# Setup of the split node ids, clearing of the running results, and how the one-hot builders read ids in both edge sweeps

A Trainium2 kernel in raw Bass, reviewed for correctness before it was run.

## The reference

~~~python
import numpy as np
import jax
import jax.numpy as jnp
def _softmax(x, axis=-1):
    return jax.nn.softmax(x, axis=axis)
def _gelu(x):
    return jax.nn.gelu(x, approximate=True)
def _silu(x):
    return jax.nn.silu(x)
def _sigmoid(x):
    return jax.nn.sigmoid(x)
def _layernorm(x, axis=-1, eps=1e-05):
    m = jnp.mean(x, axis=axis, keepdims=True)
    v = jnp.var(x, axis=axis, keepdims=True)
    return (x - m) / jnp.sqrt(v + eps)
def _scatter_add(tgt, idx, src, axis=0):
    return tgt.at[idx].add(src)
def _segment_sum(src, seg, n):
    return jax.ops.segment_sum(src, seg, n)
kernel_name = 'mk_gnn_preln_d1_gnn_r8_4d08a3'
def setup_inputs(seed: int=0):
    np.random.seed(seed)
    _w = jnp.asarray
    def _rec_inputs():
        import jax
        import jax.numpy as jnp
        _gk = jax.random.key(seed)
        x = -0.000202 + 1 * jax.random.normal(jax.random.fold_in(_gk, 1), (12500, 64), jnp.float32)
        src = jax.random.randint(jax.random.fold_in(_gk, 2), (400000,), 0, 12500, jnp.int32)
        dst = jax.random.randint(jax.random.fold_in(_gk, 3), (400000,), 0, 12500, jnp.int32)
        _o = jnp.argsort(dst, stable=True)
        src = src[_o]
        dst = dst[_o]
        edge_attr_32 = -5.16925e-05 + 1.00005 * jax.random.normal(jax.random.fold_in(_gk, 12), (400000, 32), jnp.float32)
        return (x, src, dst, edge_attr_32)
    x, src, dst, edge_attr_32 = _rec_inputs()
    def _L0_gnn_setup():
        import jax, jax.numpy as jnp
        import numpy as np
        N_NODES = 12500
        N_EDGES = 400000
        EDGE_OUT = 32
        HID = 128
        NODE_OUT = 64
        N_GRAPHS = 16
        key = jax.random.key(seed)
        ks = jax.random.split(key, 9)
        x = jax.random.normal(ks[0], (N_NODES, 64), dtype=jnp.float32)
        edge_index = jax.random.randint(ks[1], (2, N_EDGES), 0, N_NODES, dtype=jnp.int64)
        edge_attr = jax.random.normal(ks[2], (N_EDGES, EDGE_OUT), dtype=jnp.float32)
        u = jax.random.normal(ks[3], (N_GRAPHS, 1), dtype=jnp.float32)
        batch = jnp.sort(jax.random.randint(ks[4], (N_NODES,), 0, N_GRAPHS, dtype=jnp.int64))
        d_in = 3 * EDGE_OUT + 1
        W1 = jax.random.normal(ks[5], (d_in, HID), dtype=jnp.float32) / np.sqrt(d_in)
        b1 = jnp.zeros((HID,), dtype=jnp.float32)
        W2 = jax.random.normal(ks[6], (HID, NODE_OUT), dtype=jnp.float32) / np.sqrt(HID)
        b2 = jnp.zeros((NODE_OUT,), dtype=jnp.float32)
        return {'x': x, 'edge_index': edge_index, 'edge_attr': edge_attr, 'u': u, 'batch': batch, 'W1': W1, 'b1': b1, 'W2': W2, 'b2': b2}
    _L0_gnn_all = _L0_gnn_setup()
    _L0_gnn_in = {k: v for k, v in _L0_gnn_all.items() if k in ('u', 'W1', 'b1', 'W2', 'b2')}
    del _L0_gnn_all
    return {'x': x, 'src': src, 'dst': dst, 'edge_attr_32': edge_attr_32, 'L0_gnn_u': _L0_gnn_in['u'], 'L0_gnn_W1': _L0_gnn_in['W1'], 'L0_gnn_b1': _L0_gnn_in['b1'], 'L0_gnn_W2': _L0_gnn_in['W2'], 'L0_gnn_b2': _L0_gnn_in['b2']}
def reference(x, src, dst, edge_attr_32, L0_gnn_u, L0_gnn_W1, L0_gnn_b1, L0_gnn_W2, L0_gnn_b2):
    import jax
    import jax.numpy as jnp
    def _L0_gnn_ref(x, edge_index, edge_attr, u, batch, W1, b1, W2, b2):
        import jax, jax.numpy as jnp
        import numpy as np
        N_NODES = 12500
        N_EDGES = 400000
        EDGE_OUT = 32
        HID = 128
        NODE_OUT = 64
        N_GRAPHS = 16
        N = x.shape[0]
        row = edge_index[0]
        seg_sum = jax.ops.segment_sum(edge_attr, row, num_segments=N)
        seg_max = jax.ops.segment_max(edge_attr, row, num_segments=N)
        cnt = jax.ops.segment_sum(jnp.ones((edge_attr.shape[0], 1), edge_attr.dtype), row, num_segments=N)
        seg_mean = seg_sum / jnp.maximum(cnt, 1.0)
        seg_max = jnp.where(cnt > 0, seg_max, 0.0)
        h = jnp.concatenate([seg_sum, seg_max, seg_mean, u[batch]], axis=1)
        h = jax.nn.relu(h @ W1 + b1)
        return h @ W2 + b2
    edge_index = jnp.stack([src, dst])
    batch0 = jnp.zeros((12500,), jnp.int32)
    h = jnp.maximum(_layernorm(x, axis=-1), 0.0)
    x = x + _L0_gnn_ref(h, edge_index, edge_attr_32, L0_gnn_u, batch0, L0_gnn_W1, L0_gnn_b1, L0_gnn_W2, L0_gnn_b2)
    return x
_drawn_inputs = setup_inputs
def setup_inputs(seed=0):
    import zlib
    import numpy as np
    out = dict(_drawn_inputs(seed))
    spreads = {'L0_gnn_b1': (0.0, 0.289), 'L0_gnn_b2': (0.0, 0.1)}
    factors = {'L0_gnn_u': 3.002}
    for name, (base, spread) in spreads.items():
        noise = np.random.default_rng([zlib.crc32(name.encode()), seed]).standard_normal(out[name].shape)
        drawn = base * np.exp(spread * noise) if base else spread * noise
        out[name] = jnp.asarray(drawn.astype(out[name].dtype))
    for name, factor in factors.items():
        out[name] = (out[name] * factor).astype(out[name].dtype)
    return out
~~~

## The kernel before

This version passed the check below.

~~~python
from contextlib import ExitStack
import numpy as np
import concourse.bass as bass
from concourse import mybir
FP32 = mybir.dt.float32
BF16 = mybir.dt.bfloat16
I32 = mybir.dt.int32
ALU = mybir.AluOpType
ACT = mybir.ActivationFunctionType
AXIS_X = mybir.AxisListType.X
FLT_MAX = float(np.finfo(np.float32).max)
def build(nc, x, src, edge_attr, u, w1, b1, w2, b2, out, rows):
    P = 128
    EDGES, FEAT = edge_attr.shape
    NODES, NODE_OUT = x.shape
    HID = w1.shape[1]
    BLOCKS = -(-NODES // P)
    TILES = EDGES // P
    GROUP = 5
    GROUPS = 5
    CHUNK = GROUP * GROUPS
    CHUNKS = TILES // CHUNK
    assert EDGES == P * CHUNK * CHUNKS
    WINDOW = 64
    SLOTS = 7
    HALVES = BLOCKS // SLOTS
    ROUNDS = HALVES // 2
    assert ROUNDS * 2 * SLOTS == BLOCKS
    FOLD = 8
    LAG_FOLD = 3
    CAT = 3 * FEAT
    FULL_P = NODES // BLOCKS
    REST = NODES - FULL_P * BLOCKS
    BANK_COLS = 512
    src_view = src.rearrange("(p t) -> p t", p=P)
    edge_view = edge_attr.rearrange("(p t) f -> p (t f)", p=P)
    ctx = ExitStack()
    with ctx:
        def sb(name, shape, dt):
            return ctx.enter_context(nc.sbuf_tensor(name, shape, dt))
        def ps(name, shape, dt):
            return ctx.enter_context(nc.psum_tensor(name, shape, dt))
        def sem(name):
            return ctx.enter_context(nc.semaphore(name))
        iota_i = sb("iota_i", [P, P], I32)
        iota_b = sb("iota_b", [P, P], BF16)
        iota_f = sb("iota_f", [P, WINDOW], FP32)
        before_f = sb("before_f", [P, P], FP32)
        before_b = sb("before_b", [P, P], BF16)
        ident_f = sb("ident_f", [P, P], FP32)
        ident_b = sb("ident_b", [P, P], BF16)
        zeros_b = sb("zeros_b", [P, P], BF16)
        zeros_f = sb("zeros_f", [P, P], FP32)
        late = sb("late", [P, (2 + HALVES) * SLOTS * NODE_OUT], FP32)
        src_i = late[:, GROUPS * GROUP * P:GROUPS * GROUP * P + TILES].bitcast(I32)
        hot_block_tf = late[0:BLOCKS, 0:GROUPS * GROUP * P].rearrange("p (g m) -> p g m", g=GROUPS)
        run_sum = sb("run_sum", [P, SLOTS + BLOCKS, FEAT], FP32)
        run_max = sb("run_max", [P, SLOTS + BLOCKS, FEAT], FP32)
        owner = run_sum[:, :, :].rearrange("p b f -> p (b f)")[:, 0:TILES]
        block_of = run_max[:, :, :].rearrange("p b f -> p (b f)")[:, 0:TILES]
        x_sb = sb("x_sb", [P, (2 + HALVES) * SLOTS * NODE_OUT], FP32)
        ids_2 = x_sb[:, :].bitcast(BF16)
        owner_2 = ids_2[:, 0:2 * TILES].rearrange("p (t w) -> p t w", w=2)
        block_2 = ids_2[:, BLOCKS * NODE_OUT:BLOCKS * NODE_OUT + 2 * TILES].rearrange("p (t w) -> p t w", w=2)
        owner_c = sb("owner_c", [P, CHUNK, 2], BF16)
        block_c = sb("block_c", [P, CHUNK, 2], BF16)
        hot_block = sb("hot_block", [P, CHUNK, BLOCKS], BF16)
        hot_owner = sb("hot_owner", [P, CHUNK, P], BF16)
        window = sb("window", [P, SLOTS, WINDOW * FEAT], FP32)
        lent = window[:, :, :].rearrange("p s n -> p (s n)").bitcast(BF16)
        hot_block_t = lent[0:BLOCKS, 0:CHUNK * P].rearrange("p (g m) -> p g m", g=GROUPS)
        earlier = lent[:, CHUNK * P:2 * CHUNK * P].rearrange("p (g m) -> p g m", g=GROUPS)
        start_sb = sb("start_sb", [BLOCKS, GROUP, P], FP32)
        picked = sb("picked", [P, GROUP, P], BF16)
        position_f = sb("position_f", [P, CHUNK], FP32)
        position = sb("position", [P, CHUNK], I32)
        edges = sb("edges", [P, GROUPS, GROUP * FEAT], FP32)
        count = sb("count", [BLOCKS, P], FP32)
        cumul = sb("cumul", [BLOCKS, P], FP32)
        block_base = sb("block_base", [BLOCKS, 1], FP32)
        offset = sb("offset", [BLOCKS, P], FP32)
        count_t = sb("count_t", [P, BLOCKS], FP32)
        left_t = sb("left_t", [P, BLOCKS], FP32)
        next_t = sb("next_t", [P, BLOCKS + SLOTS], FP32)
        most_p = sb("most_p", [P, 1], FP32)
        most = sb("most", [1, 1], FP32)
        passes_i = sb("passes_i", [1, 1], I32)
        masked = sb("masked", [P, 2, WINDOW * FEAT], FP32)
        window_at = sb("window_at", [P, 2, SLOTS], I32)
        left_s = sb("left_s", [P, SLOTS], FP32)
        valid = sb("valid", [P, 2, SLOTS, WINDOW], FP32)
        sign = sb("sign", [P, SLOTS, WINDOW], FP32)
        bound = sb("bound", [P, SLOTS, WINDOW], FP32)
        part_sum = sb("part_sum", [P, 2, SLOTS, FEAT], FP32)
        part_max = sb("part_max", [P, 2, SLOTS, FEAT], FP32)
        divisor = sb("divisor", [P, BLOCKS], FP32)
        per_count = sb("per_count", [P, SLOTS + BLOCKS], FP32)
        nonempty = sb("nonempty", [P, SLOTS + BLOCKS], FP32)
        w1_sb = sb("w1_sb", [CAT, HID], FP32)
        w1_u = sb("w1_u", [HID, 1], FP32)
        b1_sb = sb("b1_sb", [HID, 1], FP32)
        u_sb = sb("u_sb", [HID, 1], FP32)
        bias1 = sb("bias1", [HID, 1], FP32)
        w2_sb = sb("w2_sb", [HID, NODE_OUT], FP32)
        b2_sb = sb("b2_sb", [P, NODE_OUT], FP32)
        cat = sb("cat", [P, SLOTS, CAT], FP32)
        cat_t = sb("cat_t", [CAT, SLOTS * P], FP32)
        hidden = sb("hidden", [HID, SLOTS * P], FP32)
        start_ps = ps("start_ps", [P, BANK_COLS], FP32)
        hot_t_ps = ps("hot_t_ps", [P, 2 * BANK_COLS], BF16)
        same_ps = ps("same_ps", [P, 2 * BANK_COLS], FP32)
        place_ps = ps("place_ps", [P, 3 * BANK_COLS], FP32)
        misc_ps = ps("misc_ps", [P, BANK_COLS], FP32)
        src_loaded = sem("src_loaded")
        weights_loaded = sem("weights_loaded")
        x_cleared = sem("x_cleared")
        x_loaded = sem("x_loaded")
        pad_written = sem("pad_written")
        const_made = sem("const_made")
        const_cast = sem("const_cast")
        split_done = sem("split_done")
        chunk_copied = sem("chunk_copied")
        count_hot = sem("count_hot")
        counted = sem("counted")
        offset_step = sem("offset_step")
        offset_pe = sem("offset_pe")
        passes_ready = sem("passes_ready")
        hot_ready = sem("hot_ready")
        hot_transposed = sem("hot_transposed")
        hot_copied = sem("hot_copied")
        hot_cast = sem("hot_cast")
        same_ready = sem("same_ready")
        earlier_ready = sem("earlier_ready")
        start_copied = sem("start_copied")
        start_moved = sem("start_moved")
        place_ready = sem("place_ready")
        picked_sum = sem("picked_sum")
        position_ready = sem("position_ready")
        edges_loaded = [sem(f"edges_loaded{k}") for k in range(GROUPS)]
        edges_sent = [sem(f"edges_sent{k}") for k in range(GROUPS)]
        group_begun = sem("group_begun")
        windows_placed = sem("windows_placed")
        window_loaded = [sem(f"window_loaded{s}") for s in range(SLOTS)]
        left_copied = sem("left_copied")
        valid_made = sem("valid_made")
        sign_made = sem("sign_made")
        bound_made = sem("bound_made")
        window_clipped = sem("window_clipped")
        max_taken = sem("max_taken")
        window_masked = sem("window_masked")
        window_summed = sem("window_summed")
        sum_folded = sem("sum_folded")
        pass_moved = sem("pass_moved")
        pass_begun = sem("pass_begun")
        mlp_prep = sem("mlp_prep")
        x_biased = sem("x_biased")
        half_added = sem("half_added")
        room_added = sem("room_added")
        cat_ready = sem("cat_ready")
        cat_transposed = sem("cat_transposed")
        cat_copied = sem("cat_copied")
        hidden_summed = sem("hidden_summed")
        hidden_ready = sem("hidden_ready")
        out_summed = sem("out_summed")
        out_added = sem("out_added")
        out_ready = sem("out_ready")
        out_written = sem("out_written")
        PLACE_BANK = [0, 1, 0, 1, 2]
        PLACE_USER = [3, 3, 2, 2, 5]
        COUNT_SPANS = [(0, CHUNK // 2), (CHUNK // 2, CHUNK)]
        LAG_TRANSPOSE, LAG_SAME, LAG_EARLIER, LAG_PLACE = 1, 2, 3, 4
        LAST_STEP = CHUNKS * GROUPS - 1 + LAG_PLACE
        HALF = 2 * P
        BANK_TILES = BANK_COLS // P
        sum_banks = [place_ps[:, k * BANK_COLS:k * BANK_COLS + FOLD * FEAT] for k in range(2)]
        SPANS = [(0, 4), (4, SLOTS)]
        cat_banks = [same_ps[0:CAT, k * BANK_COLS:(k + 1) * BANK_COLS] for k in range(2)]
        hid_banks = [place_ps[:, 2 * BANK_COLS:3 * BANK_COLS], start_ps[:, :]]
        def load_passes(eng):
            eng.wait_ge(passes_ready, 1)
            return eng.value_load(passes_i[0:1, 0:1], min_val=1, max_val=-(-EDGES // WINDOW))
        def has(n, lag):
            return not isinstance(n, int) or lag <= n < CHUNKS * GROUPS + lag
        def place_slot(j):
            return place_ps[:, PLACE_BANK[j] * BANK_COLS:PLACE_BANK[j] * BANK_COLS + P]
        block = ctx.enter_context(nc.Block())
        @block.sync
        def _(sp):
            sp.dma_start(src_i, src_view).then_inc(src_loaded, 16)
            sp.wait_ge(const_made, 3)
            sp.dma_start(rows[EDGES:EDGES + WINDOW, :].rearrange("(p r) f -> p (r f)", p=16),
                         zeros_f[0:16, :]).then_inc(pad_written, 16)
            sp.dma_start(w1_sb[:, :], w1[0:CAT, :]).then_inc(weights_loaded, 16)
            sp.dma_start(w1_u[:, :], w1[CAT, :].rearrange("(h o) -> h o", o=1)).then_inc(weights_loaded, 16)
            sp.dma_start(b1_sb[:, :], b1.rearrange("(h o) -> h o", o=1)).then_inc(weights_loaded, 16)
            sp.dma_start(u_sb[:, :], u[0:1, :].to_broadcast([HID, 1])).then_inc(weights_loaded, 16)
            sp.dma_start(w2_sb[:, :], w2[:, :]).then_inc(weights_loaded, 16)
            sp.dma_start(b2_sb[:, :], b2.rearrange("(o n) -> o n", o=1).to_broadcast([P, NODE_OUT]))\
                .then_inc(weights_loaded, 16)
            def load_group(c, k):
                at = (c * CHUNK + k * GROUP) * FEAT
                sp.dma_start(edges[:, k, :], edge_view[:, bass.ds(at, GROUP * FEAT)]).then_inc(edges_loaded[k], 16)
            for k in range(GROUPS):
                load_group(0, k)
            with sp.Fori(1, CHUNKS) as c:
                for k in range(GROUPS):
                    sp.wait_ge(edges_sent[k], c * (16 * GROUP))
                    load_group(c, k)
            sp.wait_ge(x_cleared, 1)
            X0 = 2 * SLOTS * NODE_OUT
            sp.dma_start(x_sb[0:FULL_P, X0:], x[0:FULL_P * BLOCKS, :].rearrange("(p b) n -> p (b n)", b=BLOCKS))\
                .then_inc(x_loaded, 16)
            sp.dma_start(x_sb[FULL_P:FULL_P + 1, X0:X0 + REST * NODE_OUT],
                         x[FULL_P * BLOCKS:NODES, :].rearrange("(p b) n -> p (b n)", b=REST)).then_inc(x_loaded, 16)
            sp.wait_ge(pad_written, 16)
            sp.wait_ge(out_ready, 1)
            sp.dma_start(out[0:FULL_P * BLOCKS, :].rearrange("(p b) n -> p (b n)", b=BLOCKS), late[0:FULL_P, X0:])\
                .then_inc(out_written, 16)
            sp.dma_start(out[FULL_P * BLOCKS:NODES, :].rearrange("(p b) n -> p (b n)", b=REST),
                         late[FULL_P:FULL_P + 1, X0:X0 + REST * NODE_OUT]).then_inc(out_written, 16)
            sp.wait_ge(out_written, 32)
        @block.gpsimd
        def _(pool):
            nc.gpsimd.memset(before_f[:, :], 1.0).then_inc(const_made, 1)
            nc.gpsimd.memset(ident_f[:, :], 0.0).then_inc(const_made, 1)
            nc.gpsimd.memset(zeros_f[:, :], 0.0).then_inc(const_made, 1)
            nc.gpsimd.iota(iota_i[:, :], pattern=[[1, P]], base=0, channel_multiplier=0).then_inc(const_made, 1)
            pool.wait_ge(const_made, 4)
            nc.gpsimd.affine_select(out=before_f[:, :], in_=before_f[:, :], compare_op=ALU.is_gt, fill=0.0,
                                    base=0, pattern=[[1, P]], channel_multiplier=-1).then_inc(const_made, 1)
            nc.gpsimd.affine_select(out=ident_f[:, :], in_=ident_f[:, :], compare_op=ALU.not_equal, fill=1.0,
                                    base=0, pattern=[[1, P]], channel_multiplier=-1).then_inc(const_made, 1)
            with pool.Fori(0, CHUNKS) as c:
                for k in range(GROUPS):
                    pool.wait_ge(position_ready, c * GROUPS + (k + 1))
                    pool.wait_ge(edges_loaded[k], c * 16 + 16)
                    pool.sem_inc(group_begun, 1)
                    for j in range(GROUP):
                        t = k * GROUP + j
                        nc.gpsimd.indirect_dma_start(
                            out=rows[:, :], out_offset=bass.IndirectOffsetOnAxis(ap=position[:, t:t + 1], axis=0),
                            in_=edges[:, k, j * FEAT:(j + 1) * FEAT], in_offset=None).then_inc(edges_sent[k], 16)
            for k in range(GROUPS):
                pool.wait_ge(edges_sent[k], CHUNKS * GROUP * 16)
            pool.wait_ge(pad_written, 16)
            passes = load_passes(pool)
            def gather(half, k):
                nc.gpsimd.indirect_dma_start(
                    out=window[:, k, :], out_offset=None, in_=rows[:, :],
                    in_offset=bass.IndirectOffsetOnAxis(ap=window_at[:, half, k:k + 1], axis=0))\
                    .then_inc(window_loaded[k], 16)
            pool.sem_inc(window_masked, 1)
            pool.wait_ge(windows_placed, 1)
            for s in range(SLOTS - 1):
                gather(0, s)
            with pool.Fori(0, passes * ROUNDS) as i:
                for h in range(2):
                    for s in range(SLOTS):
                        b = i * (2 * SLOTS) + (h * SLOTS + s)
                        k = (h * SLOTS + s) % 2
                        pool.wait_ge(window_summed, b + (LAG_FOLD - 1))
                        pool.wait_ge(window_clipped, b + 1)
                        nc.gpsimd.tensor_tensor(masked[:, k, :].rearrange("p (r f) -> p r f", f=FEAT),
                                                window[:, s, :].rearrange("p (r f) -> p r f", f=FEAT),
                                                valid[:, h, s, :].unsqueeze(2).to_broadcast([P, WINDOW, FEAT]),
                                                ALU.mult).then_inc(window_masked, 1)
                        pool.wait_ge(windows_placed, i * 2 + (h + (1 if s == 0 else 2)))
                        pool.wait_ge(window_masked, b + 1)
                        pool.wait_ge(max_taken, b + 1)
                        pool.sem_inc(group_begun, 1)
                        gather(h if s == 0 else 1 - h, (s - 1) % SLOTS)
            for s in range(SLOTS):
                pool.wait_ge(window_loaded[s], passes * (HALVES * 16) + (16 if s < SLOTS - 1 else 0))
        @block.tensor
        def _(pe):
            pe.wait_ge(const_cast, 4)
            nc.tensor.matmul(start_ps[0:BLOCKS, 0:P], zeros_b[:, 0:BLOCKS], zeros_b[:, :], start=True, stop=False)
            with pe.Fori(0, CHUNKS) as c:
                for k, (a, z) in enumerate(COUNT_SPANS):
                    pe.wait_ge(count_hot, c * 2 + (k + 1))
                    for t in range(a, z):
                        last = nc.tensor.matmul(start_ps[0:BLOCKS, 0:P], hot_block[:, t, :], hot_owner[:, t, :],
                                                start=False, stop=False)
                    last.then_inc(counted, 1)
            nc.tensor.matmul(start_ps[0:BLOCKS, 0:P], zeros_b[:, 0:BLOCKS], zeros_b[:, :], start=False, stop=True)\
                .then_inc(counted, 1)
            pe.wait_ge(offset_step, 2)
            nc.tensor.matmul(misc_ps[0:BLOCKS, 0:1], before_f[0:BLOCKS, 0:BLOCKS], cumul[:, P - 1:P],
                             start=True, stop=True).then_inc(offset_pe, 1)
            pe.wait_ge(offset_step, 4)
            nc.tensor.matmul(start_ps[0:BLOCKS, 0:P], ident_f[0:BLOCKS, 0:BLOCKS], offset[:, :],
                             start=True, stop=False, skip_group_check=True).then_inc(start_moved, 1)
            nc.tensor.transpose(misc_ps[:, 128:128 + BLOCKS], offset[:, :], ident_f[0:BLOCKS, 0:BLOCKS])
            nc.tensor.transpose(misc_ps[:, 256:256 + BLOCKS], count[:, :], ident_f[0:BLOCKS, 0:BLOCKS])\
                .then_inc(offset_pe, 1)
            pe.wait_ge(offset_step, 7)
            nc.tensor.transpose(misc_ps[0:1, 0:P], most_p[:, :], ident_f[:, :]).then_inc(offset_pe, 1)
            def transpose_tile(m, slot, j):
                if j == 0:
                    pe.wait_ge(hot_ready, m + 1)
                    if not isinstance(m, int) or m > 0:
                        pe.wait_ge(hot_copied, m)
                last = nc.tensor.transpose(hot_t_ps[0:BLOCKS, j * P:(j + 1) * P],
                                           hot_block[:, slot * GROUP + j, :], ident_b[:, :])
                if j == GROUP - 1:
                    last.then_inc(hot_transposed, 1)
            def match_tile(m, slot, j):
                if j == 0:
                    pe.wait_ge(hot_cast, m + 1)
                if j in (0, BANK_TILES) and (not isinstance(m, int) or m > 0):
                    pe.wait_ge(earlier_ready, m * 2 - (1 if j == 0 else 0))
                hot = hot_block_t[:, slot, j * P:(j + 1) * P]
                last = nc.tensor.matmul(same_ps[:, j * P:(j + 1) * P], hot, hot, start=True, stop=True)
                if j in (BANK_TILES - 1, GROUP - 1):
                    last.then_inc(same_ready, 1)
            def place_tile(m, slot, j):
                t = slot * GROUP + j
                if j == 0:
                    pe.wait_ge(earlier_ready, m * 2 + 2)
                pe.wait_ge(start_copied, m * GROUP + (j + 1))
                nc.tensor.matmul(start_ps[0:BLOCKS, 0:P], hot_block[:, t, :], hot_owner[:, t, :],
                                 start=False, stop=False, skip_group_check=True).then_inc(start_moved, 1)
                if not isinstance(m, int) or m * GROUP + j >= PLACE_USER[j]:
                    pe.wait_ge(picked_sum, m * GROUP + (j + 1 - PLACE_USER[j]))
                nc.tensor.matmul(place_slot(j), hot_block_tf[:, slot, j * P:(j + 1) * P], start_sb[:, j, :],
                                 start=True, stop=False)
                nc.tensor.matmul(place_slot(j), earlier[:, slot, j * P:(j + 1) * P], hot_owner[:, t, :],
                                 start=False, stop=True).then_inc(place_ready, 1)
            def step(n, g):
                fill = []
                if has(n, LAG_TRANSPOSE):
                    fill += [(transpose_tile, LAG_TRANSPOSE, j) for j in range(GROUP)]
                if has(n, LAG_SAME):
                    fill += [(match_tile, LAG_SAME, j) for j in range(GROUP)]
                for j in range(GROUP):
                    if has(n, LAG_PLACE):
                        place_tile(n - LAG_PLACE, (g - LAG_PLACE) % GROUPS, j)
                    for work, lag, k in fill[2 * j:2 * j + 2]:
                        work(n - lag, (g - lag) % GROUPS, k)
            for n in range(GROUPS):
                step(n, n)
            with pe.Fori(1, CHUNKS) as c:
                for g in range(GROUPS):
                    step(c * GROUPS + g, g)
            for n in range(CHUNKS * GROUPS, LAST_STEP + 1):
                step(n, n % GROUPS)
            passes = load_passes(pe)
            pe.wait_ge(mlp_prep, 4)
            for b in range(LAG_FOLD):
                if b == 2:
                    pe.wait_ge(sum_folded, 1)
                nc.tensor.matmul(sum_banks[(b + 1) % 2], zeros_b[:, :], hot_owner[:, 0:2, :], start=True, stop=True)\
                    .then_inc(window_summed, 1)
            nc.tensor.matmul(misc_ps[:, 0:SLOTS * NODE_OUT], zeros_b[:, :],
                             hot_owner[:, 0:4, 0:SLOTS * NODE_OUT // 4], start=True, stop=True)\
                .then_inc(out_summed, 1)
            def sum_window(b, k):
                pe.wait_ge(window_masked, b + 2)
                pe.wait_ge(sum_folded, b + (LAG_FOLD - 1))
                cols = FOLD * FEAT
                for r in range(WINDOW // FOLD):
                    last = nc.tensor.matmul(sum_banks[k], ident_f[:, :], masked[:, k, r * cols:(r + 1) * cols],
                                            start=(r == 0), stop=(r == WINDOW // FOLD - 1))
                last.then_inc(window_summed, 1)
            def transpose_cat(f):
                pe.wait_ge(cat_ready, f + 1)
                for n, (a, z) in enumerate(SPANS):
                    for s in range(a, z):
                        last = nc.tensor.transpose(cat_banks[n][:, (s - a) * P:(s - a + 1) * P], cat[:, s, :],
                                                   ident_f[:, :])
                    last.then_inc(cat_transposed, 1)
            def sum_hidden(f):
                for n, (a, z) in enumerate(SPANS):
                    pe.wait_ge(cat_copied, f * 2 + (n + 1))
                    nc.tensor.matmul(hid_banks[n][:, 0:(z - a) * P], w1_sb[:, :], cat_t[:, a * P:z * P],
                                     start=True, stop=True).then_inc(hidden_summed, 1)
            def sum_out(f):
                pe.wait_ge(out_added, f + 1)
                for n, (a, z) in enumerate(SPANS):
                    pe.wait_ge(hidden_ready, f * 2 + (n + 1))
                    for s in range(a, z):
                        last = nc.tensor.matmul(misc_ps[:, s * NODE_OUT:(s + 1) * NODE_OUT],
                                                hidden[:, s * P:(s + 1) * P], w2_sb[:, :], start=True, stop=True)
                last.then_inc(out_summed, 1)
            with pe.Fori(0, passes * ROUNDS) as i:
                for h in range(2):
                    for s in range(SLOTS):
                        sum_window(i * (2 * SLOTS) + (h * SLOTS + s), (h * SLOTS + s) % 2)
                        for at, work in ((2, transpose_cat), (3, sum_hidden), (4, sum_out)):
                            if s == at:
                                work(i * 2 + h)
            for work in (transpose_cat, sum_hidden, sum_out):
                work(passes * HALVES)
        @block.scalar
        def _(act):
            def copy_start(m, j):
                act.wait_ge(start_moved, m * GROUP + (j + 1))
                if not isinstance(m, int) or m > 0:
                    act.wait_ge(place_ready, m * GROUP + (j + 1 - GROUP))
                nc.scalar.activation(start_sb[:, j, :], start_ps[0:BLOCKS, 0:P], ACT.Copy).then_inc(start_copied, 1)
            def step(n, g):
                slot = (g - LAG_TRANSPOSE) % GROUPS
                for j in range(GROUP):
                    if has(n, LAG_PLACE):
                        copy_start(n - LAG_PLACE, j)
                    if j == 3 and has(n, LAG_TRANSPOSE):
                        act.wait_ge(hot_transposed, n - LAG_TRANSPOSE + 1)
                        nc.scalar.activation(hot_block_tf[:, slot, 0:HALF], hot_t_ps[0:BLOCKS, 0:HALF], ACT.Copy)
                if has(n, LAG_TRANSPOSE):
                    nc.scalar.activation(hot_block_tf[:, slot, HALF:], hot_t_ps[0:BLOCKS, HALF:GROUP * P], ACT.Copy)\
                        .then_inc(hot_copied, 1)
            for n in range(GROUPS):
                step(n, n)
            with act.Fori(1, CHUNKS) as c:
                for g in range(GROUPS):
                    step(c * GROUPS + g, g)
            for n in range(CHUNKS * GROUPS, LAST_STEP + 1):
                step(n, n % GROUPS)
            passes = load_passes(act)
            act.wait_ge(mlp_prep, 4)
            def mlp_half(f):
                for n, (a, z) in enumerate(SPANS):
                    act.wait_ge(cat_transposed, f * 2 + (n + 1))
                    nc.scalar.activation(cat_t[:, a * P:z * P], cat_banks[n][:, 0:(z - a) * P], ACT.Copy)\
                        .then_inc(cat_copied, 1)
                for n, (a, z) in enumerate(SPANS):
                    act.wait_ge(hidden_summed, f * 2 + (n + 1))
                    nc.scalar.activation(hidden[:, a * P:z * P], hid_banks[n][:, 0:(z - a) * P],
                                         ACT.Relu, bias=bias1[:, 0:1]).then_inc(hidden_ready, 1)
            with act.Fori(0, passes * HALVES) as f:
                mlp_half(f)
            mlp_half(passes * HALVES)
        @block.vector
        def _(dve):
            nc.vector.memset(zeros_b[:, :], 0.0).then_inc(const_cast, 1)
            dve.wait_ge(const_made, 6)
            nc.vector.tensor_copy(iota_b[:, :], iota_i[:, :])
            nc.vector.tensor_copy(iota_f[:, :], iota_i[:, 0:WINDOW]).then_inc(const_cast, 1)
            nc.vector.tensor_copy(before_b[:, :], before_f[:, :]).then_inc(const_cast, 1)
            nc.vector.tensor_copy(ident_b[:, :], ident_f[:, :]).then_inc(const_cast, 1)
            dve.wait_ge(src_loaded, 16)
            nc.vector.tensor_copy(block_of, src_i).then_inc(split_done, 1)
            dve.wait_ge(split_done, 1)
            nc.vector.tensor_scalar(src_i, block_of, -(BLOCKS - 1) / 2, 1.0 / BLOCKS, ALU.add, ALU.mult)\
                .then_inc(split_done, 1)
            dve.wait_ge(split_done, 2)
            nc.vector.tensor_copy(owner, src_i).then_inc(split_done, 1)
            dve.wait_ge(split_done, 3)
            nc.vector.scalar_tensor_tensor(block_of, owner, -float(BLOCKS), block_of,
                                           ALU.mult, ALU.add).then_inc(split_done, 1)
            dve.wait_ge(split_done, 4)
            nc.vector.tensor_copy(owner_2, owner.unsqueeze(2).to_broadcast([P, TILES, 2]))
            nc.vector.tensor_copy(block_2, block_of.unsqueeze(2).to_broadcast([P, TILES, 2]))\
                .then_inc(split_done, 1)
            dve.wait_ge(split_done, 5)
            dve.wait_ge(const_cast, 4)
            nc.vector.memset(run_sum[:, :, :], 0.0)
            nc.vector.memset(run_max[:, :, :], -FLT_MAX).then_inc(half_added, 1)
            def copy_chunk(c, copies):
                nc.vector.tensor_copy(owner_c[:, :, :], owner_2[:, bass.ds(c * CHUNK, CHUNK), :])
                nc.vector.tensor_copy(block_c[:, :, :], block_2[:, bass.ds(c * CHUNK, CHUNK), :])\
                    .then_inc(chunk_copied, 1)
                dve.wait_ge(chunk_copied, copies)
            def make_hot(hot, ids, values, a, z):
                pairs = values // 2
                return nc.vector.tensor_tensor(
                    hot[:, a:z, :].rearrange("p t (v w) -> p t v w", w=2),
                    ids[:, a:z, :].unsqueeze(2).to_broadcast([P, z - a, pairs, 2]),
                    iota_b[:, 0:values].rearrange("p (v w) -> p v w", w=2).unsqueeze(1)
                    .to_broadcast([P, z - a, pairs, 2]), ALU.is_equal)
            def count_chunk(c):
                for k, (a, z) in enumerate(COUNT_SPANS):
                    if not isinstance(c, int):
                        dve.wait_ge(counted, c * 2 + (k - 1))
                    make_hot(hot_block, block_c, BLOCKS, a, z)
                    make_hot(hot_owner, owner_c, P, a, z).then_inc(count_hot, 1)
            copy_chunk(0, 1)
            count_chunk(0)
            with dve.Fori(1, CHUNKS) as c:
                dve.wait_ge(count_hot, c * 2)
                copy_chunk(c, c + 1)
                count_chunk(c)
            dve.wait_ge(counted, CHUNKS * 2 + 1)
            nc.vector.tensor_copy(count[:, :], start_ps[0:BLOCKS, 0:P]).then_inc(offset_step, 1)
            dve.wait_ge(offset_step, 1)
            nc.vector.tensor_tensor_scan(cumul[:, :], count[:, :], zeros_f[0:BLOCKS, :], 0.0, ALU.add, ALU.add)\
                .then_inc(offset_step, 1)
            dve.wait_ge(offset_pe, 1)
            dve.wait_ge(offset_step, 2)
            nc.vector.tensor_copy(block_base[:, :], misc_ps[0:BLOCKS, 0:1]).then_inc(offset_step, 1)
            dve.wait_ge(offset_step, 3)
            nc.vector.scalar_tensor_tensor(offset[:, :], cumul[:, :], block_base[:, 0:1], count[:, :],
                                           ALU.add, ALU.subtract).then_inc(offset_step, 1)
            dve.wait_ge(offset_pe, 2)
            nc.vector.tensor_copy(next_t[:, 0:BLOCKS], misc_ps[:, 128:128 + BLOCKS]).then_inc(offset_step, 1)
            nc.vector.tensor_copy(count_t[:, :], misc_ps[:, 256:256 + BLOCKS]).then_inc(offset_step, 1)
            dve.wait_ge(offset_step, 6)
            nc.vector.reduce_max(most_p[:, :], count_t[:, :], axis=AXIS_X).then_inc(offset_step, 1)
            nc.vector.tensor_copy(left_t[:, :], count_t[:, :]).then_inc(offset_step, 1)
            dve.wait_ge(offset_pe, 3)
            nc.vector.reduce_max(most[:, :], misc_ps[0:1, 0:P], axis=AXIS_X).then_inc(offset_step, 1)
            dve.wait_ge(offset_step, 9)
            nc.vector.tensor_scalar(passes_i[:, :], most[:, :], (WINDOW - 1) / 2, 1.0 / WINDOW, ALU.add, ALU.mult)\
                .then_inc(passes_ready, 1)
            def cast_hot(m, slot):
                dve.wait_ge(hot_copied, m + 1)
                nc.vector.tensor_copy(hot_block_t[:, slot, :], hot_block_tf[:, slot, :]).then_inc(hot_cast, 1)
            def mark_earlier(m, slot, part):
                a, z = ((0, BANK_TILES), (BANK_TILES, GROUP))[part]
                dve.wait_ge(same_ready, m * 2 + (part + 1))
                nc.vector.tensor_tensor(earlier[:, slot, a * P:z * P].rearrange("p (j m) -> p j m", j=z - a),
                                        same_ps[:, a * P:z * P].rearrange("p (j m) -> p j m", j=z - a),
                                        before_b[:, :].unsqueeze(1).to_broadcast([P, z - a, P]), ALU.mult)\
                    .then_inc(earlier_ready, 1)
            def pick_position(m, slot, j):
                t = slot * GROUP + j
                dve.wait_ge(place_ready, m * GROUP + (j + 1))
                nc.vector.tensor_tensor_reduce(out=picked[:, j, :], in0=place_slot(j), in1=hot_owner[:, t, :],
                                               scale=1.0, scalar=0.0, op0=ALU.mult, op1=ALU.add,
                                               accum_out=position_f[:, t:t + 1]).then_inc(picked_sum, 1)
            def cast_positions(m, slot, sent):
                dve.wait_ge(picked_sum, m * GROUP + GROUP)
                if not isinstance(m, int) or m >= GROUPS:
                    dve.wait_ge(edges_sent[slot], sent * (16 * GROUP))
                mine = slice(slot * GROUP, (slot + 1) * GROUP)
                nc.vector.tensor_copy(position[:, mine], position_f[:, mine]).then_inc(position_ready, 1)
            def step(c, n, g):
                if has(n, LAG_SAME):
                    cast_hot(n - LAG_SAME, (g - LAG_SAME) % GROUPS)
                place, slot = n - LAG_PLACE, (g - LAG_PLACE) % GROUPS
                for j in range(GROUP):
                    if has(n, LAG_PLACE):
                        pick_position(place, slot, j)
                    if j in (0, 1) and has(n, LAG_EARLIER):
                        mark_earlier(n - LAG_EARLIER, (g - LAG_EARLIER) % GROUPS, j)
                    if j in (2, 3) and has(n, 0):
                        a, z = g * GROUP, (g + 1) * GROUP
                        if j == 2:
                            make_hot(hot_block, block_c, BLOCKS, a, z)
                        else:
                            make_hot(hot_owner, owner_c, P, a, z).then_inc(hot_ready, 1)
                if has(n, LAG_PLACE):
                    cast_positions(place, slot, c - 1 if g < LAG_PLACE else c)
            dve.wait_ge(count_hot, CHUNKS * 2)
            copy_chunk(0, CHUNKS + 1)
            for n in range(GROUPS):
                step(0, n, n)
            with dve.Fori(1, CHUNKS) as c:
                dve.wait_ge(hot_ready, c * GROUPS)
                copy_chunk(c, c + (CHUNKS + 1))
                for g in range(GROUPS):
                    step(c, c * GROUPS + g, g)
            for n in range(CHUNKS * GROUPS, LAST_STEP + 1):
                step(CHUNKS, n, n % GROUPS)
            nc.vector.memset(x_sb[P - 32:P, 2 * SLOTS * NODE_OUT:], 0.0)
            nc.vector.memset(x_sb[:, 0:2 * SLOTS * NODE_OUT], 0.0).then_inc(x_cleared, 1)
            nc.vector.memset(part_max[:, :, :, :], -FLT_MAX).then_inc(max_taken, 1)
            nc.vector.memset(part_sum[:, :, :, :], 0.0)
            nc.vector.memset(cat[:, :, :], 0.0)
            dve.wait_ge(weights_loaded, 6 * 16)
            nc.vector.tensor_scalar(divisor[:, :], count_t[:, :], 1.0, None, ALU.max).then_inc(mlp_prep, 1)
            nc.vector.tensor_scalar(nonempty[:, SLOTS:], count_t[:, :], 0.0, None, ALU.is_gt).then_inc(mlp_prep, 1)
            nc.vector.memset(nonempty[:, 0:SLOTS], 0.0)
            nc.vector.memset(per_count[:, 0:SLOTS], 0.0)
            nc.vector.scalar_tensor_tensor(bias1[:, :], w1_u[:, :], u_sb[:, 0:1], b1_sb[:, :], ALU.mult, ALU.add)\
                .then_inc(mlp_prep, 1)
            dve.wait_ge(mlp_prep, 3)
            nc.vector.reciprocal(per_count[:, SLOTS:], divisor[:, :]).then_inc(mlp_prep, 1)
            dve.wait_ge(mlp_prep, 4)
            dve.wait_ge(max_taken, 1)
            passes = load_passes(dve)
            def place_windows(col, half):
                nc.vector.tensor_copy(window_at[:, half, :], next_t[:, bass.ds(col, SLOTS)]).then_inc(windows_placed, 1)
            def make_masks(f, col, half):
                nc.vector.tensor_copy(left_s[:, :], left_t[:, bass.ds(col, SLOTS)]).then_inc(left_copied, 1)
                dve.wait_ge(left_copied, f + 1)
                nc.vector.tensor_tensor(valid[:, half, :, :],
                                        iota_f[:, :].unsqueeze(1).to_broadcast([P, SLOTS, WINDOW]),
                                        left_s[:, :].unsqueeze(2).to_broadcast([P, SLOTS, WINDOW]), ALU.is_lt)\
                    .then_inc(valid_made, 1)
                dve.wait_ge(valid_made, f + 1)
                nc.vector.tensor_scalar(sign[:, :, :], valid[:, half, :, :], 2.0, -1.0, ALU.mult, ALU.add)\
                    .then_inc(sign_made, 1)
                dve.wait_ge(sign_made, f + 1)
                nc.vector.tensor_scalar(bound[:, :, :], sign[:, :, :], FLT_MAX, None, ALU.mult).then_inc(bound_made, 1)
                dve.wait_ge(bound_made, f + 1)
            def take_max(f, b, half, s):
                w = window[:, s, :].rearrange("p (r f) -> p r f", f=FEAT)
                dve.wait_ge(window_loaded[s], f * 16 + 16)
                nc.vector.tensor_tensor(w, w, bound[:, s, :].unsqueeze(2).to_broadcast([P, WINDOW, FEAT]), ALU.min)\
                    .then_inc(window_clipped, 1)
                dve.wait_ge(window_clipped, b + 1)
                nc.vector.tensor_reduce(part_max[:, half, s, :], w.rearrange("p r f -> p f r"), AXIS_X, ALU.max)\
                    .then_inc(max_taken, 1)
            def fold_sum(count, half, s):
                dve.wait_ge(window_summed, count)
                nc.vector.tensor_reduce(part_sum[:, half, s, :],
                                        sum_banks[(half * SLOTS + s) % 2].rearrange("p (r f) -> p f r", f=FEAT),
                                        AXIS_X, ALU.add).then_inc(sum_folded, 1)
            def add_half(f, col, half, taken, folded):
                mine = bass.ds(col, SLOTS)
                dve.wait_ge(max_taken, taken)
                dve.wait_ge(sum_folded, folded)
                nc.vector.tensor_tensor(run_max[:, mine, :], run_max[:, mine, :], part_max[:, half, :, :], ALU.max)
                nc.vector.tensor_tensor(run_sum[:, mine, :], run_sum[:, mine, :], part_sum[:, half, :, :], ALU.add)\
                    .then_inc(half_added, 1)
                dve.wait_ge(half_added, f + 2)
                nc.vector.tensor_tensor(cat[:, :, FEAT:2 * FEAT], run_max[:, mine, :],
                                        nonempty[:, mine].unsqueeze(2).to_broadcast([P, SLOTS, FEAT]), ALU.mult)
                nc.vector.tensor_copy(cat[:, :, 0:FEAT], run_sum[:, mine, :])
                nc.vector.tensor_tensor(cat[:, :, 2 * FEAT:CAT], run_sum[:, mine, :],
                                        per_count[:, mine].unsqueeze(2).to_broadcast([P, SLOTS, FEAT]), ALU.mult)\
                    .then_inc(cat_ready, 1)
            def add_out(f, col):
                dve.wait_ge(out_summed, f + 1)
                cols = bass.ds(col * NODE_OUT, SLOTS * NODE_OUT)
                nc.vector.tensor_tensor(late[:, cols], x_sb[:, cols], misc_ps[:, 0:SLOTS * NODE_OUT], ALU.add)\
                    .then_inc(out_added, 1)
            dve.wait_ge(x_loaded, 32)
            nc.vector.tensor_tensor(x_sb[:, :].rearrange("p (b n) -> p b n", n=NODE_OUT),
                                    x_sb[:, :].rearrange("p (b n) -> p b n", n=NODE_OUT),
                                    b2_sb[:, :].unsqueeze(1).to_broadcast([P, (2 + HALVES) * SLOTS, NODE_OUT]),
                                    ALU.add).then_inc(x_biased, 1)
            dve.wait_ge(x_biased, 1)
            place_windows(0, 0)
            with dve.Fori(0, passes) as q:
                nc.vector.tensor_scalar(next_t[:, BLOCKS:], next_t[:, 0:SLOTS], float(WINDOW), float(EDGES),
                                        ALU.add, ALU.min).then_inc(pass_moved, 1)
                dve.wait_ge(pass_moved, q * 2 + 1)
                dve.sem_inc(pass_begun, 1)
                with dve.Fori(0, ROUNDS) as r:
                    for h in range(2):
                        f = q * HALVES + (r * 2 + h)
                        col = r * (2 * SLOTS) + h * SLOTS
                        place_windows(col + SLOTS, 1 - h)
                        make_masks(f, col, h)
                        for s in range(SLOTS):
                            b = q * BLOCKS + (r * (2 * SLOTS) + (h * SLOTS + s))
                            take_max(f, b, h, s)
                            back = s - LAG_FOLD
                            fold_sum(b + 1, h if back >= 0 else 1 - h, back % SLOTS)
                            if s == LAG_FOLD - 1:
                                add_half(f, col, 1 - h, b + (2 - LAG_FOLD), b + 1)
                            if s == 1:
                                add_out(f, col)
                dve.wait_ge(windows_placed, q * HALVES + (HALVES + 1))
                nc.vector.tensor_scalar(next_t[:, 0:BLOCKS], next_t[:, 0:BLOCKS], float(WINDOW), float(EDGES),
                                        ALU.add, ALU.min)
                nc.vector.tensor_scalar(left_t[:, :], left_t[:, :], float(WINDOW), None, ALU.subtract)\
                    .then_inc(pass_moved, 1)
                dve.wait_ge(pass_moved, q * 2 + 2)
                dve.sem_inc(pass_begun, 1)
            halves, blocks = passes * HALVES, passes * BLOCKS
            for k in range(LAG_FOLD):
                fold_sum(blocks + (k + 1), 1, SLOTS - LAG_FOLD + k)
            last, room = slice(BLOCKS, BLOCKS + SLOTS), slice(0, SLOTS)
            nc.vector.tensor_tensor(run_max[:, last, :], run_max[:, last, :], run_max[:, room, :], ALU.max)
            nc.vector.tensor_tensor(run_sum[:, last, :], run_sum[:, last, :], run_sum[:, room, :], ALU.add)\
                .then_inc(room_added, 1)
            dve.wait_ge(room_added, 1)
            add_half(halves, BLOCKS, 1, blocks + 1, blocks + LAG_FOLD)
            add_out(halves, BLOCKS)
            add_out(halves + 1, BLOCKS + SLOTS)
            dve.wait_ge(out_added, halves + 2)
            nc.vector.sem_inc(out_ready, 1)
def kernel(x, src, dst, edge_attr_32, L0_gnn_u, L0_gnn_W1, L0_gnn_b1, L0_gnn_W2, L0_gnn_b2):
    import concourse.bacc as bacc
    from concourse.bass_utils import run_bass_kernel_spmd
    nc = bacc.Bacc("TRN2", target_bir_lowering=False, num_devices=1)
    given = {"x": x, "src": src, "edge_attr": edge_attr_32, "u": L0_gnn_u, "w1": L0_gnn_W1, "b1": L0_gnn_b1,
             "w2": L0_gnn_W2, "b2": L0_gnn_b2}
    arrays, aps = {}, {}
    for name, value in given.items():
        a = np.ascontiguousarray(value)
        arrays[f"in_{name}"] = a
        aps[name] = nc.dram_tensor(f"in_{name}", a.shape, mybir.dt.from_np(a.dtype), kind="ExternalInput").ap()
    edges, feat = aps["edge_attr"].shape
    out = nc.dram_tensor("out", aps["x"].shape, FP32, kind="ExternalOutput").ap()
    rows = nc.dram_tensor("sorted_rows", (edges + 64, feat), FP32, kind="Internal").ap()
    build(nc, aps["x"], aps["src"], aps["edge_attr"], aps["u"], aps["w1"], aps["b1"], aps["w2"], aps["b2"], out, rows)
    r = run_bass_kernel_spmd(nc, [arrays], core_ids=[0])
    return r.results[0]["out"]
~~~

## The change

The change drops the per-chunk staging copies `owner_c` and `block_c`, so that `make_hot` reads `owner_2` and `block_2` directly at a chunk offset held in a register. This removes two small Vector copies and the self-waits around them from every chunk of both sweeps. It also takes setup work off the Vector engine: ScalarE now writes the paired `owner_2`, and GpSimd clears `run_sum` and `run_max`. Two new semaphores, `owner_paired` and `results_cleared`, join the three engines, and the `half_added` count is rebased.

~~~diff
--- before.py
+++ after.py
@@ -61,10 +61,8 @@
         x_sb = sb("x_sb", [P, (2 + HALVES) * SLOTS * NODE_OUT], FP32)
         ids_2 = x_sb[:, :].bitcast(BF16)
         owner_2 = ids_2[:, 0:2 * TILES].rearrange("p (t w) -> p t w", w=2)
         block_2 = ids_2[:, BLOCKS * NODE_OUT:BLOCKS * NODE_OUT + 2 * TILES].rearrange("p (t w) -> p t w", w=2)
-        owner_c = sb("owner_c", [P, CHUNK, 2], BF16)
-        block_c = sb("block_c", [P, CHUNK, 2], BF16)
         hot_block = sb("hot_block", [P, CHUNK, BLOCKS], BF16)
         hot_owner = sb("hot_owner", [P, CHUNK, P], BF16)
         window = sb("window", [P, SLOTS, WINDOW * FEAT], FP32)
         lent = window[:, :, :].rearrange("p s n -> p (s n)").bitcast(BF16)
@@ -118,9 +116,10 @@
         pad_written = sem("pad_written")
         const_made = sem("const_made")
         const_cast = sem("const_cast")
         split_done = sem("split_done")
-        chunk_copied = sem("chunk_copied")
+        owner_paired = sem("owner_paired")
+        results_cleared = sem("results_cleared")
         count_hot = sem("count_hot")
         counted = sem("counted")
         offset_step = sem("offset_step")
         offset_pe = sem("offset_pe")
@@ -229,8 +228,12 @@
             nc.gpsimd.affine_select(out=before_f[:, :], in_=before_f[:, :], compare_op=ALU.is_gt, fill=0.0,
                                     base=0, pattern=[[1, P]], channel_multiplier=-1).then_inc(const_made, 1)
             nc.gpsimd.affine_select(out=ident_f[:, :], in_=ident_f[:, :], compare_op=ALU.not_equal, fill=1.0,
                                     base=0, pattern=[[1, P]], channel_multiplier=-1).then_inc(const_made, 1)
+            pool.wait_ge(owner_paired, 1)
+            pool.wait_ge(split_done, 5)
+            nc.gpsimd.memset(run_sum[:, :, :], 0.0)
+            nc.gpsimd.memset(run_max[:, :, :], -FLT_MAX).then_inc(results_cleared, 1)
             with pool.Fori(0, CHUNKS) as c:
                 for k in range(GROUPS):
                     pool.wait_ge(position_ready, c * GROUPS + (k + 1))
                     pool.wait_ge(edges_loaded[k], c * 16 + 16)
@@ -392,8 +395,11 @@
             for work in (transpose_cat, sum_hidden, sum_out):
                 work(passes * HALVES)
         @block.scalar
         def _(act):
+            act.wait_ge(split_done, 3)
+            nc.scalar.activation(owner_2, owner.unsqueeze(2).to_broadcast([P, TILES, 2]), ACT.Copy)\
+                .then_inc(owner_paired, 1)
             def copy_start(m, j):
                 act.wait_ge(start_moved, m * GROUP + (j + 1))
                 if not isinstance(m, int) or m > 0:
                     act.wait_ge(place_ready, m * GROUP + (j + 1 - GROUP))
@@ -448,38 +454,28 @@
             dve.wait_ge(split_done, 3)
             nc.vector.scalar_tensor_tensor(block_of, owner, -float(BLOCKS), block_of,
                                            ALU.mult, ALU.add).then_inc(split_done, 1)
             dve.wait_ge(split_done, 4)
-            nc.vector.tensor_copy(owner_2, owner.unsqueeze(2).to_broadcast([P, TILES, 2]))
             nc.vector.tensor_copy(block_2, block_of.unsqueeze(2).to_broadcast([P, TILES, 2]))\
                 .then_inc(split_done, 1)
             dve.wait_ge(split_done, 5)
+            dve.wait_ge(owner_paired, 1)
             dve.wait_ge(const_cast, 4)
-            nc.vector.memset(run_sum[:, :, :], 0.0)
-            nc.vector.memset(run_max[:, :, :], -FLT_MAX).then_inc(half_added, 1)
-            def copy_chunk(c, copies):
-                nc.vector.tensor_copy(owner_c[:, :, :], owner_2[:, bass.ds(c * CHUNK, CHUNK), :])
-                nc.vector.tensor_copy(block_c[:, :, :], block_2[:, bass.ds(c * CHUNK, CHUNK), :])\
-                    .then_inc(chunk_copied, 1)
-                dve.wait_ge(chunk_copied, copies)
-            def make_hot(hot, ids, values, a, z):
+            def make_hot(hot, ids, values, c, a, z):
                 pairs = values // 2
                 return nc.vector.tensor_tensor(
                     hot[:, a:z, :].rearrange("p t (v w) -> p t v w", w=2),
-                    ids[:, a:z, :].unsqueeze(2).to_broadcast([P, z - a, pairs, 2]),
+                    ids[:, bass.ds(c * CHUNK + a, z - a), :].unsqueeze(2).to_broadcast([P, z - a, pairs, 2]),
                     iota_b[:, 0:values].rearrange("p (v w) -> p v w", w=2).unsqueeze(1)
                     .to_broadcast([P, z - a, pairs, 2]), ALU.is_equal)
             def count_chunk(c):
                 for k, (a, z) in enumerate(COUNT_SPANS):
                     if not isinstance(c, int):
                         dve.wait_ge(counted, c * 2 + (k - 1))
-                    make_hot(hot_block, block_c, BLOCKS, a, z)
-                    make_hot(hot_owner, owner_c, P, a, z).then_inc(count_hot, 1)
-            copy_chunk(0, 1)
+                    make_hot(hot_block, block_2, BLOCKS, c, a, z)
+                    make_hot(hot_owner, owner_2, P, c, a, z).then_inc(count_hot, 1)
             count_chunk(0)
             with dve.Fori(1, CHUNKS) as c:
-                dve.wait_ge(count_hot, c * 2)
-                copy_chunk(c, c + 1)
                 count_chunk(c)
             dve.wait_ge(counted, CHUNKS * 2 + 1)
             nc.vector.tensor_copy(count[:, :], start_ps[0:BLOCKS, 0:P]).then_inc(offset_step, 1)
             dve.wait_ge(offset_step, 1)
@@ -535,20 +531,16 @@
                         mark_earlier(n - LAG_EARLIER, (g - LAG_EARLIER) % GROUPS, j)
                     if j in (2, 3) and has(n, 0):
                         a, z = g * GROUP, (g + 1) * GROUP
                         if j == 2:
-                            make_hot(hot_block, block_c, BLOCKS, a, z)
+                            make_hot(hot_block, block_2, BLOCKS, c, a, z)
                         else:
-                            make_hot(hot_owner, owner_c, P, a, z).then_inc(hot_ready, 1)
+                            make_hot(hot_owner, owner_2, P, c, a, z).then_inc(hot_ready, 1)
                 if has(n, LAG_PLACE):
                     cast_positions(place, slot, c - 1 if g < LAG_PLACE else c)
-            dve.wait_ge(count_hot, CHUNKS * 2)
-            copy_chunk(0, CHUNKS + 1)
             for n in range(GROUPS):
                 step(0, n, n)
             with dve.Fori(1, CHUNKS) as c:
-                dve.wait_ge(hot_ready, c * GROUPS)
-                copy_chunk(c, c + (CHUNKS + 1))
                 for g in range(GROUPS):
                     step(c, c * GROUPS + g, g)
             for n in range(CHUNKS * GROUPS, LAST_STEP + 1):
                 step(CHUNKS, n, n % GROUPS)
@@ -567,8 +559,9 @@
             dve.wait_ge(mlp_prep, 3)
             nc.vector.reciprocal(per_count[:, SLOTS:], divisor[:, :]).then_inc(mlp_prep, 1)
             dve.wait_ge(mlp_prep, 4)
             dve.wait_ge(max_taken, 1)
+            dve.wait_ge(results_cleared, 1)
             passes = load_passes(dve)
             def place_windows(col, half):
                 nc.vector.tensor_copy(window_at[:, half, :], next_t[:, bass.ds(col, SLOTS)]).then_inc(windows_placed, 1)
             def make_masks(f, col, half):
@@ -603,9 +596,9 @@
                 dve.wait_ge(sum_folded, folded)
                 nc.vector.tensor_tensor(run_max[:, mine, :], run_max[:, mine, :], part_max[:, half, :, :], ALU.max)
                 nc.vector.tensor_tensor(run_sum[:, mine, :], run_sum[:, mine, :], part_sum[:, half, :, :], ALU.add)\
                     .then_inc(half_added, 1)
-                dve.wait_ge(half_added, f + 2)
+                dve.wait_ge(half_added, f + 1)
                 nc.vector.tensor_tensor(cat[:, :, FEAT:2 * FEAT], run_max[:, mine, :],
                                         nonempty[:, mine].unsqueeze(2).to_broadcast([P, SLOTS, FEAT]), ALU.mult)
                 nc.vector.tensor_copy(cat[:, :, 0:FEAT], run_sum[:, mine, :])
                 nc.vector.tensor_tensor(cat[:, :, 2 * FEAT:CAT], run_sum[:, mine, :],
~~~

## The check

The check is the build for the chip, then a run in the instruction-level simulator with its race detector on. The run must end, and the outputs must be finite and agree with the reference within bounds. The ways it can end:

A. it passes
B. a data race: two accesses to the same memory (SBUF, PSUM or DRAM) that nothing orders, a PSUM bank conflict among them
C. a semaphore race: a wait that different increments can meet, or an increment or clear that is not ordered with a wait and can change what the wait sees
D. deadlock or hang: instructions wait on each other for ever, whether the build finds the cycle, the simulator stops, or the run times out
E. NaN or inf turns up in an output or on the way
F. wrong values: finite, but they differ from the reference by more than the check allows
G. a read of memory that was never written or still holds another tile's data, or an access out of bounds
H. the build refuses the kernel: no space, an operand or instruction that the hardware rules do not allow, or a check of the builder such as low-precision accumulation
I. the chip stops the program with an error

## The review, before the run

Sizes: BLOCKS = 98, TILES = 3125, CHUNK = 25, CHUNKS = 125, HALVES = 14.

**Clearing `run_sum`/`run_max` on GpSimd.** These tensors hold `owner` and `block_of` during the split, so an early memset would destroy ids.
- `owner` is read by DVE's fourth split step and by the new ACT copy. `block_of` is last read by the `block_2` copy, which is the fifth `split_done`.
- Pool waits on `owner_paired` 1 and `split_done` 5, so every reader and writer is covered.
- DVE next touches the tensors in `add_half`, after `dve.wait_ge(results_cleared, 1)`.
- Only the second memset increments. This is the least trusted place, since every earlier Pool compute instruction carried its own increment. Completion of the second implies the first, because each core works through instructions in order and completion needs all eight. The passing kernel already leans on ordered Pool completions: `sp.wait_ge(const_made, 3)` has a fourth increment right behind it.

**`owner_2` on ACT.**
- `act.wait_ge(split_done, 3)` follows the write of `owner`. The concurrent DVE step only reads `owner`.
- ACT writes bytes 0 to 12500 of each `x_sb` row. DVE writes `block_2` from byte 12544 to 25044. They do not overlap.
- DVE waits on `owner_paired` before the first `make_hot`.
- Values are at most 127, exact in bf16. The 6250 elements per partition fit ScalarE's limit.

**`half_added`.** The old extra increment came from the DVE memset. Now trip f makes the count f+1, and the wait is `f + 1`. The closing `add_half(halves, ...)` reaches halves+1 and waits for halves+1. No other wait uses this semaphore.

**Dynamic slices.**
- `bass.ds(c * CHUNK + a, z - a)` with c up to 124 ends at 3100 + 25 = 3125, exactly TILES.
- Count spans (0,12) and (12,25), and step spans of 5, match the `hot[:, a:z, :]` columns.
- The step offset is c·25 + 5g for step n = 5c + g, the same tiles as before. The tail passes c = 125, but `has(n, 0)` is false there.
- Free dimensions remain three. A dynamic slice followed by `unsqueeze` and `to_broadcast` already builds, as in `nonempty[:, mine].unsqueeze(2)`. The offset is a multiple of 4 bytes.

**Dropped self-waits on `count_hot`, `hot_ready` and `chunk_copied`.** They protected only the staging buffers.
- Count sweep: `counted >= 2c + k - 1` is exactly PE's increment for the same span of the preceding chunk, so `hot_block` and `hot_owner` are free. The wait for 251 equals 125·2 + 1 and closes the sweep.
- Placement sweep: step n overwrites the slot of n-5. Step n-1 ran `pick_position(n-5)` for all five tiles, so `place_ready` shows PE's reads finished. `cast_positions` waited for `picked_sum`, so DVE's own reads finished too.
- DVE's later read of `hot_owner` follows its write through `hot_ready`, PE and `place_ready`.

**Reuse of `x_sb`.** Ids are now read until step 624, and then `x_sb` is memset. The last `hot_ready` is 625. PE waits for it in `transpose_tile(624)`, ACT follows, and DVE waits for `hot_copied` 625 in `cast_hot(624)` at step 626. The memsets come after step 628, and the x loads wait on `x_cleared`. Even without assuming in-order reads, the chain is closed.

**Deadlock.** Pool's new waits come after its six `const_made` increments, which are all DVE needs from it for the split. ACT needs only `split_done` 3. DVE then needs ACT's single copy. There is no cycle. No semaphore gains a second incrementing engine.

**Other.** SBUF use falls and the semaphore count rises by one. PSUM use and the arithmetic are unchanged. All of `owner_2`, `run_sum` and `run_max` is written before use. Extra register offsets in the placement loop are few beside its existing register-valued waits.

Chances: A 0.90, B 0.04, C 0.01, D 0.01, E 0.005, F 0.01, G 0.005, H 0.015, I 0.005.

Forecast: A.

## The result

The version passed the check.

## Which parts matter

Each of these was run through the same check:

- the change without its part at lines 233 to 396 (from `with pool.Fori(0, CHUNKS) as c:`) of the kernel before: deadlocked ("DeadlockException: Deadlock detected! / simulate(): machine quiescent with 41 timeline(s) still parked — deadlock: /   core 0 I-1371: parked on SemWait { wait: SyncWait { sync_type: semaphore, id: 116, ant_name: Some("hot_transposed"), wait_mode: sem_ge_imm, wait_value: Some(1), wait_reg: None }, receive_overhead_ns: 8 }")

## Why

**The moved clear of `run_sum` and `run_max`.** During the split these tensors hold `owner` and `block_of`, so a clear that ran too soon would overwrite node ids. After the split step, `owner` has two readers: DVE's `scalar_tensor_tensor`, which makes `split_done` 4, and the new ACT copy, which makes `owner_paired` 1. The last reader of `block_of` is the `block_2` copy, which makes `split_done` 5. Pool waits for both, with `pool.wait_ge(owner_paired, 1)` and `pool.wait_ge(split_done, 5)`. DVE first touches the cleared tensors in `add_half`, after `dve.wait_ge(results_cleared, 1)`. Without the wait on `owner_paired`, the clear would be unordered with ACT's read of `owner`. That variant was not run.

Only the second memset carries `results_cleared`. The first has no increment of its own; it relies on standing earlier on the same engine. The full version passed with the race detector on, so the check accepts that order.

**`owner_2` written by ACT.** ACT waits for `split_done` 3, the increment on DVE's write of `owner`. It writes bytes 0 to 12500 of each `x_sb` row, while `block_2` starts at byte 98·64·2 = 12544. The two engines write disjoint parts. DVE waits for `owner_paired` before its first `make_hot`.

**The run with a part left out.** The part covers two insertions: Pool's waits and memsets just before `with pool.Fori(0, CHUNKS) as c:`, and ACT's copy before `def copy_start`. Without them nothing increments `owner_paired`, while DVE still waits for it.

In code order on DVE, `dve.wait_ge(owner_paired, 1)` stands before `count_chunk(0)`, which makes the first `count_hot`. PE's first wait in the count sweep has c = 0 and k = 0, so it needs `count_hot` 1. PE's `transpose_tile` comes after that sweep and is the only place that increments `hot_transposed`. ACT first waits on it at n = 1, for the value 1 − 1 + 1 = 1. That is the parked wait in the message: `ant_name: Some("hot_transposed")` with `wait_value: Some(1)`. So ACT waits for PE, PE for DVE, and DVE for an increment that no longer exists. The message prints only ACT's wait; the other links come from the code.

**The rebased count.** The old DVE memset gave `half_added` one increment before any half. With it gone, `add_half` number f brings the count to f + 1, and the line is now `dve.wait_ge(half_added, f + 1)`. Left at `f + 2`, DVE would wait for an increment that only its own next `add_half` could give. That variant was not run.

**The dropped staging buffers.** `make_hot` now reads `bass.ds(c * CHUNK + a, z - a)`. At c = 124 the slice ends at 3100 + 25 = 3125 = TILES. In the tail c is 125, but `has(n, 0)` is false there. The removed self-waits guarded `owner_c` and `block_c`, which no longer exist. Reuse of the hot buffers is guarded elsewhere: by `counted` in the first sweep, and by `place_ready` and `picked_sum` in the second.

**`x_sb` read for longer.** The ids are read up to step 624, and the clearing memsets follow step 628. Between them `cast_hot(624)` waits for `hot_copied` 625, which follows the last `hot_ready` through PE and ACT.

The evidence does not settle which single wait is indispensable, since the only partial run removed both producers together and kept DVE's waits on them. It also shows nothing about speed.

## On a chip

The simulator pass leaves open whether, on silicon, the `run_sum` memset has always landed when the later `run_max` memset increments `results_cleared`. The Trainium skill's "GPSIMD Engine Reference" says that each core begins the next instruction after finishing its share of the last, and that an instruction completes when all eight cores are done, which for writes means that the data has landed in SBUF. This favours the code, though the page does not say that a later instruction's completion covers an earlier instruction's writes. No chip run is shown.

## The review in hindsight

The forecast was right. The deciding step was the one on the cleared tensors: "Pool waits on `owner_paired` 1 and `split_done` 5, so every reader and writer is covered." It listed both later readers of `owner` and the last reader of `block_of` and matched them to increments, instead of trusting the new semaphores by name.

The deadlock paragraph named the same dependency that the partial run exposes: "DVE then needs ACT's single copy." With that copy and Pool's memsets removed, the machine stops as this sentence implies. The count of `half_added` and the tile limit of 3125 were also worked out with numbers.

The place given least trust, the first memset without its own increment, raised no complaint from the race detector. No real flaw stands out. No variant that leaves a single wait out was run.

## What to carry to other kernels

When work on aliased storage moves to another engine, list every reader and writer of the old contents and match each to an increment that the new writer waits for, then find the wait in front of the first use of the new contents. When an increment goes away, recount every wait on that semaphore; when a wait is added, confirm that the increments it needs can be reached without it. A deadlock message may name a wait far from the missing increment, as `hot_transposed` did here, so follow the chain back through each engine's code order.
